# A change to a kernel

A Trainium2 kernel in raw Bass. Each change is traced through the code before it is run; then its result is given, and at the end why.

## The inputs

From the reference program:

~~~python
kernel_name = 'mk_sandwich_d1_jaxref_r8_a56e11'
_drawn_inputs = setup_inputs
def setup_inputs(seed: int=0):
    np.random.seed(seed)
    _w = jnp.asarray
    def _L0_attn_setup():
        import jax, jax.numpy as jnp
        import numpy as np
        DIM = 128
        BATCH = 4
        SEQ = 512
        key = jax.random.key(seed)
        ks = jax.random.split(key, 5)
        s = 1.0 / np.sqrt(DIM)
        x = jax.random.normal(ks[0], (BATCH, SEQ, DIM), dtype=jnp.float32)
        W_in = jax.random.uniform(ks[1], (DIM, DIM), jnp.float32, -s, s)
        b_in = jax.random.uniform(ks[2], (DIM,), jnp.float32, -s, s)
        W_out = jax.random.uniform(ks[3], (DIM, DIM), jnp.float32, -s, s)
        b_out = jax.random.uniform(ks[4], (DIM,), jnp.float32, -s, s)
        decay = jnp.float32(0.25)
        mix = jnp.float32(0.5)
        return {'x': x, 'W_in': W_in, 'b_in': b_in, 'W_out': W_out, 'b_out': b_out, 'decay': decay, 'mix': mix}
    _L0_attn_in = _L0_attn_setup()
    def _L0_ffn_setup():
        import jax, jax.numpy as jnp
        import numpy as np
        E = 8
        TOPK = 2
        D = 128
        F = 512
        B, S = (2, 64)
        def _gmm(x, W, expert_onehot):
            return jnp.einsum('te,td,edf->tf', expert_onehot, x, W)
        key = jax.random.key(seed)
        k1, k2, k3, k4, k5 = jax.random.split(key, 5)
        scale_d = 1.0 / np.sqrt(D)
        scale_f = 1.0 / np.sqrt(F)
        return {'inputs': jax.random.normal(k1, (B, S, D), jnp.float32), 'gate_kernel': jax.random.normal(k2, (D, E), jnp.float32) * scale_d, 'w0': jax.random.normal(k3, (E, D, F), jnp.float32) * scale_d, 'w1': jax.random.normal(k4, (E, D, F), jnp.float32) * scale_d, 'wo': jax.random.normal(k5, (E, F, D), jnp.float32) * scale_f}
    _L0_ffn_in = _L0_ffn_setup()
    _d = {'L0_attn_x': _L0_attn_in['x'], 'L0_attn_W_in': _L0_attn_in['W_in'], 'L0_attn_b_in': _L0_attn_in['b_in'], 'L0_attn_W_out': _L0_attn_in['W_out'], 'L0_attn_b_out': _L0_attn_in['b_out'], 'L0_attn_decay': _L0_attn_in['decay'], 'L0_attn_mix': _L0_attn_in['mix'], 'L0_ffn_gate_kernel': _L0_ffn_in['gate_kernel'], 'L0_ffn_w0': _L0_ffn_in['w0'], 'L0_ffn_w1': _L0_ffn_in['w1'], 'L0_ffn_wo': _L0_ffn_in['wo']}
    _x0 = _d['L0_attn_x']
    _d['L0_attn_x'] = jax.random.normal(jax.random.fold_in(jax.random.key(seed), 1), (8, 512, 128), dtype=_x0.dtype)
    del _x0
    return _d
def setup_inputs(seed=0):
    import zlib
    import numpy as np
    out = dict(_drawn_inputs(seed))
    spreads = {}
    factors = {}
    for name, (base, spread) in spreads.items():
        noise = np.random.default_rng([zlib.crc32(name.encode()), seed]).standard_normal(out[name].shape)
        drawn = base * np.exp(spread * noise) if base else spread * noise
        out[name] = jnp.asarray(drawn.astype(out[name].dtype))
    for name, factor in factors.items():
        out[name] = (out[name] * factor).astype(out[name].dtype)
    return out
~~~

## The kernel

This version passes the check below. Parts that the changes do not touch are left out, as marked.

~~~python
from contextlib import ExitStack
import concourse.bass as bass
from concourse import mybir
F32 = mybir.dt.float32
F32R = mybir.dt.float32r
BF16 = mybir.dt.bfloat16
I32 = mybir.dt.int32
U32 = mybir.dt.uint32
ALU = mybir.AluOpType
ACT = mybir.ActivationFunctionType
AX = mybir.AxisListType
P = 128
B, S, D = 8, 512, 128
E, F, K = 8, 512, 2
T = B * S
G = S // P
FC = F // P
EPS = 1e-5
REGION = T + P
ROW = D + 3
# ... lines 21 to 23 left out
WCOLS = E * F
W_CHUNKS = WCOLS // D
BIAS_ROWS = 96
STEP = 8
PHASES = B - 1
EARLY_TILES = STEP * 3 // 2 - (E - 1)
FULL_TILES = STEP * (PHASES - 1)
LAST_TILES = TILES - FULL_TILES
FIRST_OLD_TILES = FULL_TILES + STEP
OLD_TILES = FULL_TILES + STEP + E - 1
CLASSES = 3
ROUNDS = range(PHASES - 1)
RING = 16
Y_SLOTS = 4
ROWS = 3
REST = 6
X_LOADS = 5
# ... lines 41 to 46 stand in the diff
                    gate_in, w0_in, w1_in, wo_in, out):
    ctx = ExitStack()
    with ctx:
        def sb(name, shape, dt=F32):
            return ctx.enter_context(nc.sbuf_tensor("sb_" + name, shape, dt))
        def sem(name):
            return ctx.enter_context(nc.semaphore(name))
        def pair(name, shape, dt=F32):
            return [sb(f"{name}{n}", shape, dt) for n in range(2)]
        expert_rows = nc.dram_tensor("expert_rows", [E * REGION + SPARE * P, ROW], F32)
        pair_rows = nc.dram_tensor("pair_rows", [T * K, D], F32)
        x = sb("x", [P, B * G, D])
        w_raw = sb("w_raw", [P, 3 * WCOLS])
        w_raw_chunks = w_raw[:].rearrange("p (c d) -> p c d", d=D)
        w_parts = sb("w_parts", [P, 2 * W_CHUNKS, 2, D], F32R)
        w_inT = sb("w_inT", [P, D])
        w_outT = sb("w_outT", [P, D])
        gate = sb("gate", [P, E])
        b_in = sb("b_in", [P, 1])
        b_rows = sb("b_rows", [BIAS_ROWS, D])
        b_part = [sb(f"b_part{n}", [BIAS_ROWS, D], BF16) for n in range(3)]
        b_parts = sb("b_parts", [BIAS_ROWS, D], BF16)
        decay = sb("decay", [P, 1])
        mix = sb("mix", [P, 1])
        one_minus_mix = sb("one_minus_mix", [P, 1])
        decay_row = sb("decay_row", [P, S])
        ident = sb("ident", [P, P])
        ones_f = sb("ones_f", [P, P])
        ones_b = sb("ones_b", [P, P], BF16)
        before_b = sb("before_b", [P, P], BF16)
        eps = sb("eps", [P, 1])
        minus_half = sb("minus_half", [P, 1])
        unused = sb("unused", [P, 1])
        expert_i = sb("expert_i", [P, E], I32)
        expert_f = sb("expert_f", [P, E])
# ... lines 82 to 87 left out
        stats1, stats2, stats3 = (pair(f"stats{n}_", [P, G, 6]) for n in (1, 2, 3))
        mv1, mv2, mv3 = (pair(f"mv{n}_", [P, G, 2]) for n in (1, 2, 3))
        sd1, sd2, sd3 = (pair(f"sd{n}_", [P, G]) for n in (1, 2, 3))
        rs1, rs2, rs3 = (pair(f"rs{n}_", [P, G]) for n in (1, 2, 3))
# ... lines 92 to 95 left out
        nm1, nm3 = (pair(f"nm{n}_", [P, G]) for n in (1, 3))
        nm2 = sb("nm2", [P, B * G])
        early = sb("early", [P, 12 * S])
        mixed, hidden, xn1_flat, shifted, states, xn2T = (
            [early[:, n * S:(n + 1) * S] for n in (k, k + 1)] for k in range(0, 12, 2))
        xn1 = [flat.rearrange("p (j d) -> p j d", j=G) for flat in xn1_flat]
        w_in, w_out = (xn2T[1][:, n * D:(n + 1) * D] for n in (0, 1))
        b_rest, b_rest2 = (xn2T[1][0:BIAS_ROWS, n * D:(n + 1) * D] for n in (2, 3))
        row = [sb(f"row{n}", [P, G, ROW]) for n in range(ROWS)]
        top8 = pair("top8_", [P, G, 8])
        choice8 = pair("choice8_", [P, G, 8], U32)
        choice_f = pair("choice_f", [P, K, G])
        onehot = pair("onehot", [P, K, G, E], BF16)
        taken = pair("taken", [P, G + 1, E], BF16)
        rank_f = pair("rank_f", [P, G, E])
        place4 = pair("place4_", [P, K, G, E])
        place = [sb(f"place{n}", [P, K, G], I32) for n in range(ROWS)]
        count_i = pair("count_i", [P, E], I32)
# ... lines 114 to 139 left out
        pad_start_i = sb("pad_start_i", [P, E], I32)
        taken_rows = sb("taken_rows", [P, RING, ROW])
        y_rows = [sb(f"y_rows{n}", [P, D]) for n in range(Y_SLOTS)]
        not_first = sb("not_first", [P, PAIRS])
        tanh_gap, signed = pair("tanh_gap", [P, PAIRS]), sb("signed", [P, PAIRS])
# ... lines 145 to 150 stand in the diff
        pair_cols = G * K * D
        pairs_in = [w_raw[:, 4 * F + n * pair_cols:4 * F + (n + 1) * pair_cols] for n in range(6)]
        pairs_in += [early[:, n * pair_cols:(n + 1) * pair_cols] for n in range(2)]
        def pairs_of(first, end):
            if first >= 6:
                return early[:, (first - 6) * pair_cols:(end - 6) * pair_cols]
            return w_raw[:, 4 * F + first * pair_cols:4 * F + end * pair_cols]
        def half_of_pairs(b, k):
            return pairs_in[b].rearrange("p (j k d) -> p j k d", k=K, d=D)[:, :, k, :]
# ... lines 160 to 162 left out
        bank = [ctx.enter_context(nc.psum_tensor(f"bank{n}", [P, 512], F32)) for n in range(8)]
        p_xeT, p_l1, p_l2, p_gatedT = bank[:4]
        p_y = bank[4:6]
        p_wT = bank[5]
        def p_first(b):
            return {1: bank[4], 2: bank[3]}.get(b, bank[6])
        def p_second(b):
            return bank[5] if b == 1 else bank[7]
        def before_in(bank_of, b):
            return max([n for n in range(b) if bank_of(n) is bank_of(b)], default=-1)
        s_x = [sem(f"x_in{n}") for n in range(X_LOADS)]
        s_small, s_bias_in = sem("small_in"), sem("bias_in")
        s_w_in = [sem("w0_in"), sem("w1_in"), sem("wo_in")]
        s_w_hi, s_w0_lo, s_w1_lo = sem("w_hi"), sem("w0_lo"), sem("w1_lo")
        s_pool_const, s_pool_step, s_const = sem("pool_const"), sem("pool_step"), sem("const")
        s_wT_ps, s_wT = sem("wT_ps"), sem("wT")
        s_apart = sem("waited_apart")
        names_a = ("stats1 mv1 sd1 rs1 xn1 xn1T_ps shifted mixed hidden_ps hidden states attn_ps "
                   "nm1 nm3 stats2 mv2 sd2 rs2 x1 nm2 stats3 mv3 sd3 rs3 xn2 "
                   "xn2T_ps xn2T gate_ps top8 choice choice_f onehot taken total "
                   "rank_ps rank place4 place count late2 late3 late_rs2 late_rs3")
# ... lines 184 to 189 stand in the diff
        names_c = ("xeT_ps x_hi x_lo l1_ps l2_ps silu gated gatedT_ps gatedT y_ps y not_first y_pair "
                   "tanh signed y_weight")
        c = {n: sem("c_" + n) for n in names_c.split()}
        s_rows_in = [sem(f"tile_in{n}") for n in range(RING)]
        s_y_sent = [sem(f"y_sent{n}") for n in range(Y_SLOTS)]
        names_d = "out_end m stats mv sd rs nm normed normed_here normed_end out x1"
        d = {n: sem("d_" + n) for n in names_d.split()}
        s_pairs_in = [sem(f"pairs_in{n}") for n in range(len(GROUPS))]
        s_half_in = [sem(f"half_in{n}") for n in range(2)]
        s_out = sem("out_written")
# ... lines 200 to 207 left out
        def first_tile(p):
            return (0, EARLY_TILES)[p] if p < 2 else STEP * (p - 1)
        def tiles_of_phase(p):
            return range(first_tile(p), first_tile(p + 1) if p < PHASES else TILES)
        def w_split(n):
            size = 2 * W_CHUNKS // W_SPLITS
            return n * size, size
        def subtract_hi(eng, first, size):
            span = slice(first, first + size)
            return eng.tensor_tensor(w_parts[:, span, 1, :], w_raw_chunks[:, span],
                                     w_parts[:, span, 0, :].bitcast(F32), ALU.subtract)
        def x_tile(b, j):
            return x[:, b * G + j, :]
        def sums(n):
            return half_of_pairs(n // G, 0)[:, n % G, :]
        def slots():
            for t in range(TILES + 5):
                yield t // STEP, t % STEP, t
        def is_tile(t):
            return 0 <= t < TILES
        def is_batch(b):
            return 0 <= b < B
        block = ctx.enter_context(nc.Block())
        @block.sync
        def _(sp):
# ... lines 233 to 242 left out
            sp.dma_start(b_rows[:], b_out_in.rearrange("(o n) -> o n", o=1).broadcast_to(
                [BIAS_ROWS, D])).then_inc(s_bias_in, 16)
# ... lines 245 to 251 left out
            sp.dma_start(w_raw[:, 2 * WCOLS:].rearrange("p (e c n) -> p e c n", e=E, c=FC),
                         wo_in.rearrange("e (c p) n -> p e c n", p=P)).then_inc(s_w_in[2], 16)
            def load_tile(t):
                first = sp.value_load(tile_row_i[0:1, t:t + 1], min_val=0,
                                      max_val=E * REGION + (SPARE - 1) * P)
                sp.dma_start(taken_rows[:, t % RING, :],
                             expert_rows[bass.ds(first, P), :]).then_inc(s_rows_in[t % RING], 16)
            for p in range(PHASES + 1):
                if p == PHASES:
                    sp.wait_ge(a["count"], B)
                    for e in range(E):
                        first = sp.value_load(pad_start_i[0:1, e:e + 1], min_val=e * REGION,
                                              max_val=e * REGION + T)
                        sp.dma_start(expert_rows[bass.ds(first, P), :],
# ... lines 266 to 323 left out
        def _(pool):
            pool.memset(ident[:], 0.0)
            pool.memset(before_b[:], 1.0)
            pool.memset(ones_f[:], 1.0)
            pool.memset(ones_b[:], 1.0)
            pool.memset(pad_row[:], 0.0).then_inc(s_pool_step, 1)
            pool.wait_ge(s_pool_step, 1)
            pool.affine_select(out=ident[:], in_=ident[:], compare_op=ALU.not_equal, fill=1.0,
                               base=0, pattern=[[-1, P]], channel_multiplier=1)
            pool.affine_select(out=before_b[:], in_=before_b[:], compare_op=ALU.is_gt, fill=0.0,
                               base=0, pattern=[[1, P]], channel_multiplier=-1)
            pool.memset(pad_row[:, D:D + 1], float(NO_PAIR))
# ... lines 336 to 338 left out
            pool.iota(tile_i[:], pattern=[[P, LAST_TILES]], base=0,
                      channel_multiplier=0).then_inc(s_pool_const, 1)
            pool.wait_ge(s_pool_const, 1)
# ... lines 342 to 344 left out
            def late_power(k, late, b, mv, sd, rs):
                pool.wait_ge(a[f"mv{k}"], b + 1)
                pool.tensor_tensor(sd[:], mv[:, :, 1], eps[:].broadcast_to([P, G]),
                                   ALU.add).then_inc(a[f"late{k}"], 1)
                pool.wait_ge(a[f"late{k}"], late + 1)
                pool.tensor_tensor(rs[:], sd[:], minus_half[:].broadcast_to([P, G]),
                                   ALU.pow).then_inc(a[f"late_rs{k}"], 1)
            def rest_power():
                pool.wait_ge(rest["mv"], 1)
                pool.tensor_tensor(rest_sd[:], rest_mv[:, :, 1],
                                   eps[:].broadcast_to([P, (B - REST) * G]),
                                   ALU.add).then_inc(rest["sd"], 1)
                pool.wait_ge(rest["sd"], 1)
                pool.tensor_tensor(rest_rs[:], rest_sd[:],
                                   minus_half[:].broadcast_to([P, (B - REST) * G]),
                                   ALU.pow).then_inc(rest["rs"], 1)
            def send_row(b, n):
                if not is_batch(b):
# ... lines 363 to 366 left out
                pool.indirect_dma_start(
                    expert_rows[:, :],
                    bass.IndirectOffsetOnAxis(ap=place[b % ROWS][:, k, j:j + 1], axis=0),
                    row[b % ROWS][:, j, :], None).then_inc(
                        s_early_sent if b == 1 and j < G // 2 else s_sent[b % ROWS], 16)
            def send_y(t):
# ... lines 373 to 378 left out
                pool.indirect_dma_start(
                    pair_rows[:, :],
                    bass.IndirectOffsetOnAxis(
                        ap=y_pair[group % 2][:, t % PAIRS:t % PAIRS + 1], axis=0),
                    y_rows[slot][:], None, bounds_check=T * K - 1,
                    oob_is_err=False).then_inc(s_y_sent[slot], 16)
            def a_slot(k, s):
                b1, b2, sent = k + 4, k + 3, k + 2
# ... lines 387 to 395 stand in the diff
            def one_over_sd(g, first, end):
                pool.wait_ge(d["mv"], end)
                pool.tensor_tensor(
                    sd4[:, first * G:end * G], mv4[:, first * G:end * G, 1],
                    eps[:].broadcast_to([P, (end - first) * G]), ALU.add).then_inc(d["sd"], 1)
                pool.wait_ge(d["sd"], g + 1)
                pool.tensor_tensor(
                    rs4[:, first * G:end * G], sd4[:, first * G:end * G],
                    minus_half[:].broadcast_to([P, (end - first) * G]),
                    ALU.pow).then_inc(d["rs"], 1)
            for n in range(W_SPLITS // 2):
                pool.wait_ge(s_w_hi, n + 1)
                first, size = w_split(n)
                subtract_hi(pool, first, size // 2)
                subtract_hi(pool, first + size // 2, size // 2).then_inc(s_w0_lo, 1)
# ... lines 411 to 421 stand in the diff
                    one_over_sd(1, *SD_GROUPS[1])
                elif t == FIRST_OLD_TILES + 13:
                    one_over_sd(2, *SD_GROUPS[2])
            one_over_sd(3, *SD_GROUPS[3])
        @block.scalar
        def _(act):
            for to, of in ((decay, decay_in), (mix, mix_in)):
                act.dma_start(to[:], of.rearrange("(o n) -> o n", o=1).broadcast_to(
# ... lines 430 to 439 left out
            def normalise1(b, first, end):
# ... lines 441 to 447 left out
                for j in range(first, end):
                    last = act.activation(xn1[b % 2][:, j, :], x_tile(b, j), ACT.Identity,
                                          scale=rs[:, at + j:at + j + 1],
# ... lines 451 to 453 left out
            def shift(b):
# ... lines 455 to 457 left out
                act.activation(shifted[b % 2][:, 1:S], p_first(b)[:, 0:S - 1], ACT.Copy,
                               scale=one_minus_mix[:]).then_inc(a["shifted"], 1)
            def relu(b):
                act.wait_ge(a["hidden_ps"], b + 1)
                act.activation(hidden[b % 2], p_first(b)[:], ACT.Relu,
                               bias=b_in[:]).then_inc(a["hidden"], 1)
            def normalise3(b, first, end):
                n, to = b % 2, row[b % ROWS]
                if first == 0:
# ... lines 467 to 470 left out
                    act.activation(to[:, :, D], token2_f[:, b * G:(b + 1) * G], ACT.Copy)
                    act.wait_ge(a["nm3"], b + 1)
                for j in range(first, end):
                    last = act.activation(to[:, j, 0:D], x_tile(b, j), ACT.Identity,
                                          scale=rs3[n][:, j:j + 1], bias=nm3[n][:, j:j + 1])
                if end == G:
                    last.then_inc(a["xn2"], 1)
            def turned(b):
                act.wait_ge(a["xn2T_ps"], b + 1)
                act.activation(xn2T[b % 2], p_second(b)[:], ACT.Copy).then_inc(a["xn2T"], 1)
            def round_w(n):
                first, size = w_split(n)
                if n % (W_SPLITS // 2) == 0:
                    act.wait_ge(s_w_in[n // (W_SPLITS // 2)], 16)
                act.activation(w_parts[:, first:first + size, 0, :],
                               w_raw_chunks[:, first:first + size],
                               ACT.Copy).then_inc(s_w_hi, 1)
            def a_slot(k, s, part):
                b1, b2 = k + 4, k + 3
                if part == 0:
                    if s == 2 and is_batch(b1):
                        shift(b1)
                    elif s == 4 and is_batch(b1):
                        relu(b1)
                    elif s == 5 and is_batch(b2):
                        turned(b2)
                    elif s == 6 and is_batch(b1 + 1):
                        normalise1(b1 + 1, 1, 2)
                elif part == 1:
                    if s == 3 and is_batch(b2):
                        normalise3(b2, 0, 1)
                    elif s == 4 and is_batch(b2):
                        normalise3(b2, 3, 4)
                    elif s == 6 and is_batch(b1 + 1):
                        normalise1(b1 + 1, 2, 3)
                else:
                    if s == 3 and is_batch(b2):
                        normalise3(b2, 1, 3)
                    elif s == 5 and is_batch(b1 + 1):
                        normalise1(b1 + 1, 0, 1)
                    elif s == 6 and is_batch(b1 + 1):
                        normalise1(b1 + 1, 3, 4)
            def first_part(t):
# ... lines 514 to 519 stand in the diff
                    act.activation(silu[t % 2][:], p_l1[:], ACT.Silu).then_inc(c["silu"], 1)
            def gated_turned(t):
                if is_tile(t):
                    act.wait_ge(c["gatedT_ps"], t + 1)
                    act.activation(gatedT[t % 2][:], p_gatedT[:],
                                   ACT.Copy).then_inc(c["gatedT"], 1)
            def take_y(t):
                if is_tile(t):
# ... lines 528 to 532 left out
                    act.activation(y_rows[t % Y_SLOTS][:], p_y[t % 2][:, 0:D], ACT.Copy,
                                   scale=y_weight[group % 2][:, t % PAIRS:t % PAIRS + 1]
                                   ).then_inc(c["y"], 1)
            def tanh_of_gaps(t):
# ... lines 537 to 540 left out
                act.activation(tanh_gap[group % 2][:, 0:n], taken_rows[:, ring:ring + n, D + 2],
                               ACT.Tanh, scale=0.5).then_inc(c["tanh"], 1)
            def normalise4(g, b, first, end):
                if first == 0:
                    act.wait_ge(d["nm"], g + 1)
                for n in range(b * G + first, b * G + end):
                    last = act.activation(sums(n), sums(n), ACT.Identity,
                                          scale=rs4[:, n:n + 1], bias=nm4[:, n:n + 1])
                if end == G:
                    last.then_inc(d["normed"], 1)
            def root_last():
                last = slice((B - 1) * G, B * G)
# ... lines 553 to 555 left out
            def normalise_last():
                act.wait_ge(d["nm"], len(SD_GROUPS))
                for n in range((B - 1) * G, (B - 1) * G + G // 2):
                    last = act.activation(sums(n), sums(n), ACT.Identity,
                                          scale=rs4[:, n:n + 1], bias=nm4[:, n:n + 1])
# ... lines 561 to 564 left out
            root(1, 1, mv1, sd1)
            normalise1(1, 0, G)
            relu(0)
            shift(1)
            root(1, 2, mv1, sd1)
            normalise1(2, 0, G)
            root(2, 0, mv2, sd2)
            relu(1)
            round_w(0)
            round_w(1)
            root(3, 0, mv3, sd3)
            shift(2)
            normalise3(0, 0, G)
            round_w(2)
            turned(0)
            root(2, 1, mv2, sd2)
# ... lines 581 to 585 left out
            turned(1)
            root(1, 3, mv1, sd1)
            root(1, 4, mv1, sd1)
            root(2, 2, mv2, sd2)
            round_w(5)
            round_w(6)
            normalise1(3, 0, G)
            round_w(7)
            shift(3)
# ... lines 595 to 602 stand in the diff
                first_part(t)
                take_y(t - 4)
                tanh_of_gaps(t)
                a_slot(k, s, 0)
                gate_curve(t - 1)
# ... lines 608 to 625 left out
        def _(dve):
# ... lines 627 to 636 left out
            def constants():
                dve.wait_ge(s_pool_const, 1)
# ... lines 639 to 645 left out
                dve.tensor_scalar(decay_row[:].rearrange("p (j n) -> p j n", j=G),
                                  ones_f[:, None, :].broadcast_to([P, G, P]), decay[:], None,
                                  ALU.mult)
                dve.wait_ge(s_wT_ps, 1)
                dve.tensor_copy(w_inT[:], p_wT[:, 0:D])
                dve.tensor_copy(w_outT[:], p_wT[:, D:2 * D]).then_inc(s_wT, 1)
# ... lines 652 to 669 left out
            def mean_var(k, b, mv, of):
                wait_apart(dve, a[f"stats{k}"], b + 1)
                for j in range(G):
                    last = dve.bn_aggr(mv[b % 2][:, j, :], of[b % 2][:, j, :])
                last.then_inc(a[f"mv{k}"], 1)
# ... lines 675 to 693 left out
            def rest_sums(first, end):
                if first == 0:
                    dve.wait_ge(s_x[X_LOADS - 1], 16)
                for n in range(first, end):
                    last = dve.bn_stats(rest_stats[:, n, :], x[:, REST * G + n, :])
                if end == (B - REST) * G:
                    last.then_inc(rest["stats"], 1)
# ... lines 701 to 715 left out
            def scan(b):
                if b == 0:
                    split_bias()
                dve.wait_ge(a["hidden"], b + 1)
                dve.tensor_tensor_scan(states[b % 2], decay_row[:], hidden[b % 2], 0.0, ALU.mult,
                                       ALU.add).then_inc(a["states"], 1)
            def sums2(b):
                wait_apart(dve, a["attn_ps"], b + 1)
                for j in range(G):
                    last = dve.bn_stats(stats2[b % 2][:, j, :],
                                        p_first(b)[:, j * D:(j + 1) * D])
                last.then_inc(a["stats2"], 1)
            def residual(b):
                inverse(2, b, ROOT2, sd2, rs2)
                for j in range(G):
                    last = dve.scalar_tensor_tensor(
                        out=x_tile(b, j), in0=p_first(b)[:, j * D:(j + 1) * D],
                        scalar=rs2[b % 2][:, j:j + 1], in1=x_tile(b, j), op0=ALU.mult,
                        op1=ALU.add)
                last.then_inc(a["x1"], 1)
                minus_mean_over_sd(nm2[:, b * G:(b + 1) * G], b, mv2, rs2).then_inc(a["nm2"], 1)
            def add_nm2(b):
# ... lines 738 to 740 left out
                dve.tensor_tensor(x[:, b * G:(b + 1) * G], x[:, b * G:(b + 1) * G],
                                  nm2[:, b * G:(b + 1) * G, None].broadcast_to([P, G, D]),
                                  ALU.add).then_inc(d["x1"], 1)
            def sums3(b):
                wait_apart(dve, a["x1"], b + 1)
# ... lines 746 to 748 left out
            def offset3(b):
                inverse(3, b, ROOT3, sd3, rs3)
# ... lines 751 to 753 left out
            def top(b):
# ... lines 755 to 764 left out
                dve.tensor_tensor(row[b % ROWS][:, :, D + 2], top8[n][:, :, 1],
                                  top8[n][:, :, 0], ALU.subtract)
            def choose(b):
# ... lines 768 to 772 left out
                dve.tensor_tensor(
                    onehot[n][:].rearrange("p k j e -> p (k j) e"),
                    expert_f[:, None, :].broadcast_to([P, K * G, E]),
                    choice_f[n][:].rearrange("p k j -> p (k j)")[:, :, None].broadcast_to(
                        [P, K * G, E]), ALU.is_equal).then_inc(a["onehot"], 1)
                dve.tensor_copy(row[b % ROWS][:, :, D + 1], choice_f[n][:, 0, :])
# ... lines 779 to 786 left out
            def put(b):
                n = b % 2
                dve.wait_ge(a["rank_ps"], b + 1)
                dve.tensor_tensor(rank_f[n][:],
                                  p_second(b)[:, 0:G * E].rearrange("p (j e) -> p j e", j=G),
                                  region_f[:, None, :].broadcast_to([P, G, E]),
# ... lines 793 to 838 left out
            def experts_past(p):
# ... lines 840 to 844 left out
                done["past"] = signal(dve.tensor_tensor(
                    past[:, 0:n, 0:E], tile_f[:, 0:n, None].broadcast_to([P, n, E]),
                    ends[:, None, 1:].broadcast_to([P, n, E]), ALU.is_ge))
            def experts_of_tiles(p):
# ... lines 849 to 852 left out
                done["past_skip"] = signal(dve.tensor_tensor(
                    past_skip[:, 0:n, 0:E], past[:, 0:n, 0:E],
                    skip[:, None, :].broadcast_to([P, n, E]), ALU.mult))
            def rows_skipped(p):
# ... lines 857 to 860 left out
                dve.tensor_scalar(tile_chunk_i[:, tiles.start:tiles.stop],
                                  tile_expert[:, tiles.start:tiles.stop], float(E - 1),
                                  float(FC), ALU.min, ALU.mult)
# ... lines 864 to 910 left out
            def class_past(classes, n):
                w = classes * E
                dve.wait_ge(s_b, done["ends"])
                done["past"] = signal(dve.tensor_tensor(
                    past[:, 0:n, 0:w], tile_f[:, 0:n, None].broadcast_to([P, n, w]),
                    ends_c[:, None, 1:w + 1].broadcast_to([P, n, w]), ALU.is_ge))
            def class_of_tiles(classes, tiles):
# ... lines 918 to 922 left out
                done["past_skip"] = signal(dve.tensor_tensor(
                    past_skip[:, 0:n, 0:w], past[:, 0:n, 0:w],
                    skip_c[:, None, 0:w].broadcast_to([P, n, w]), ALU.mult))
# ... lines 926 to 936 left out
            def class_rows(classes, p):
# ... lines 938 to 947 left out
                dve.tensor_scalar(tile_chunk_i[:, tiles.start:tiles.stop], experts,
                                  float(E - 1), float(FC), ALU.min, ALU.mult)
# ... lines 950 to 953 left out
            def use_prior_tiles():
                done["clipped"] = signal(dve.tensor_scalar(
                    clipped_c[:], ends_c[:, 0:2 * E + 1], float(STEP * P), None, ALU.min))
# ... lines 957 to 981 left out
                    ALU.arith_shift_right))
                dve.wait_ge(s_b, done["tiles"])
                done["last"] = signal(dve.tensor_scalar(last_c[:, 2 * E:], tiles_i[:], float(P),
                                                        None, ALU.mult))
# ... lines 986 to 993 stand in the diff
            def a_slot(k, s, part):
                b1, b2, p = k + 4, k + 3, k + 2
                has1, has2 = is_batch(b1), is_batch(b2)
                table = 3 <= p < PHASES - 1
# ... lines 998 to 1012 left out
                if p == PHASES - 1:
# ... lines 1014 to 1017 left out
                    elif s == 2 and part == 0:
                        class_past(2, STEP)
# ... lines 1020 to 1023 left out
                    elif s == 5 and part == 0:
                        class_rows(2, p)
                    elif s == 5:
                        use_prior_tiles()
                if s == 0 and part == 0:
# ... lines 1029 to 1042 stand in the diff
                    if has2:
                        mean_var(3, b2, mv3, stats3)
                    if table:
                        expert_ends(p)
                elif s == 2 and part == 0:
# ... lines 1048 to 1052 left out
                elif s == 3 and part == 0:
                    if has2:
                        offset3(b2)
# ... lines 1056 to 1070 left out
                elif s == 6 and part == 0:
                    if has2:
                        top(b2)
                elif s == 6:
                    if has2:
                        choose(b2)
                elif s == 7 and part == 0:
                    if has1:
                        sums2(b1)
                else:
                    if has1:
                        mean_var(2, b1, mv2, stats2)
                    if has2:
                        put(b2)
            def rest_part(t):
                if is_tile(t):
                    dve.wait_ge(c["x_hi"], t + 1)
                    dve.tensor_tensor(x_lo[t % 2][:], p_xeT[:, 0:P], x_hi[t % 2][:].bitcast(F32),
                                      ALU.subtract).then_inc(c["x_lo"], 1)
            def times_gate_curve(t):
                if is_tile(t):
                    dve.wait_ge(c["silu"], t + 1)
                    dve.wait_ge(c["l2_ps"], t + 1)
                    dve.tensor_tensor(gated[t % 2][:], p_l2[:], silu[t % 2][:],
                                      ALU.mult).then_inc(c["gated"], 1)
            def pairs_of_tiles(t):
# ... lines 1097 to 1102 left out
                dve.tensor_tensor(not_first[:, 0:n], taken_rows[:, ring:ring + n, D + 1],
# ... lines 1104 to 1106 left out
                dve.tensor_tensor(y_pair[group % 2][:, 0:n], not_first[:, 0:n],
                                  taken_rows[:, ring:ring + n, D],
# ... lines 1109 to 1154 left out
            def one_over_last():
                last = slice((B - 1) * G, B * G)
# ... lines 1157 to 1180 left out
            def start1(b):
                sums1(b)
                mean_var(1, b, mv1, stats1)
            def start2(b):
                sums2(b)
                mean_var(2, b, mv2, stats2)
            def start3(b):
                sums3(b)
                mean_var(3, b, mv3, stats3)
# ... lines 1190 to 1200 left out
            residual(0)
# ... lines 1202 to 1206 left out
            residual(1)
# ... lines 1208 to 1211 left out
            mean_var(3, 1, mv3, stats3)
# ... lines 1213 to 1218 left out
            residual(2)
# ... lines 1220 to 1223 left out
            mean_var(3, 2, mv3, stats3)
            offset1(4)
            mix_rows(3)
            offset3(2)
            start1(5)
            table_start(0)
# ... lines 1230 to 1245 stand in the diff
                    table_end(1)
                elif t == 4:
                    use_tiles(1)
                    table_start(2)
# ... lines 1250 to 1252 left out
                    use_tiles(2)
                if k in ROUNDS:
                    a_slot(k, s, 0)
                times_gate_curve(t - 1)
# ... lines 1257 to 1267 stand in the diff
                if FULL_TILES - 5 <= t < FULL_TILES - 5 + B:
                    add_nm2(t - (FULL_TILES - 5))
                if t == FIRST_OLD_TILES + 6:
                    sum_pairs(0, 0)
# ... lines 1272 to 1327 left out
        def _(pe):
            pe.wait_ge(s_pool_const, 1)
            def turn_w():
                pe.wait_ge(s_small, 16 * 6)
                pe.transpose(p_wT[:, 0:D], w_in, ident[:])
                pe.transpose(p_wT[:, D:2 * D], w_out, ident[:]).then_inc(s_wT_ps, 1)
            def turn1(b):
                pe.wait_ge(a["xn1"], b + 1)
                wait(pe, a["x1"], before_in(p_first, b) + 1)
                for j in range(G):
                    last = pe.transpose(p_first(b)[:, j * P:(j + 1) * P], xn1[b % 2][:, j, :],
                                        ident[:])
# ... lines 1340 to 1342 left out
                    pe.wait_ge(s_wT, 1)
                pe.wait_ge(a["mixed"], b + 1)
                pe.matmul(p_first(b)[:], w_inT[:], mixed[b % 2], start=True,
                          stop=True).then_inc(a["hidden_ps"], 1)
# ... lines 1347 to 1356 stand in the diff
                                     stop=(j == G - 1))
                last.then_inc(a["attn_ps"], 1)
            def turn2(b):
                pe.wait_ge(a["xn2"], b + 1)
                wait(pe, a["count"], before_in(p_second, b) + 1)
                for j in range(G):
                    last = pe.transpose(p_second(b)[:, j * P:(j + 1) * P], row[b % ROWS][:, j, 0:D],
                                        ident[:])
# ... lines 1365 to 1371 left out
            def ranks(b):
                n, p_rank = b % 2, p_second(b)
                pe.wait_ge(a["total"], b + 1)
                pe.matmul(p_rank[:, G * E:(G + 1) * E], ones_b[:], taken[1 - n][:, G, :],
                          start=True, stop=True)
                if b == 1:
                    for j in (0, 1, G):
                        pe.matmul(p_rank[:, (G + 1) * E:(G + 2) * E], ones_b[:],
# ... lines 1380 to 1383 left out
                for j in range(G - 1):
                    pe.matmul(p_rank[:, (j + 1) * E:G * E], ones_b[:],
                              taken[n][:, j:j + 1, :].broadcast_to([P, G - 1 - j, E]),
                              start=False, stop=False)
                pe.matmul(p_rank[:, 0:G * E], ones_b[:],
                          taken[n][:, G:G + 1, :].broadcast_to([P, G, E]), start=False,
                          stop=True).then_inc(a["rank_ps"], 1)
            def a_slot(k, s, part):
                b1, b2 = k + 4, k + 3
                if part == 0:
                    if s == 5 and is_batch(b1):
                        times_w_out(b1)
                    elif s == 7 and is_batch(b2):
                        ranks(b2)
                else:
                    if s == 1 and is_batch(b1):
                        turn1(b1)
                    elif s == 3 and is_batch(b1):
                        times_w_in(b1)
                    elif s == 4 and is_batch(b2):
                        turn2(b2)
                    elif s == 5 and is_batch(b2):
                        times_gate(b2)
# ... lines 1407 to 1412 stand in the diff
                w_hi, w_lo = (w_parts[:, bass.ds(first_chunk, FC), part, :] for part in (0, 1))
                pe.matmul(to, x_hi, w_hi, start=True, stop=False)
                pe.matmul(to, x_lo, w_hi, start=False, stop=False)
                return pe.matmul(to, x_hi, w_lo, start=False, stop=True)
            chunks = {}
            def chunk_of(t):
                if is_tile(t):
# ... lines 1420 to 1422 left out
                    chunks[t] = pe.value_load(tile_chunk_i[0:1, t:t + 1], min_val=0,
                                              max_val=(E - 1) * FC)
            def two_layers(t):
                if not is_tile(t):
                    return
                if t == 0:
                    pe.wait_ge(s_w_hi, W_SPLITS)
                    pe.wait_ge(s_w0_lo, W_SPLITS // 2)
                n = t % 2
# ... lines 1432 to 1438 stand in the diff
            def turn_gated(t):
                if not is_tile(t):
                    return
                pe.wait_ge(c["gated"], t + 1)
                wait(pe, c["gatedT"], t)
                if t == 0:
                    pe.wait_ge(a["x1"], 3)
                for n in range(FC):
                    last = pe.transpose(p_gatedT[:, n * P:(n + 1) * P],
                                        gated[t % 2][:, n * P:(n + 1) * P], ident[:])
                last.then_inc(c["gatedT_ps"], 1)
            def last_layer(t):
                if not is_tile(t):
                    return
                if t == 0:
                    pe.wait_ge(s_w_in[2], 16)
                    pe.wait_ge(a["x1"], 2)
# ... lines 1456 to 1458 left out
                wait(pe, c["y"], t - 1)
                for n in range(FC):
                    wo = w_raw_chunks[:, bass.ds(chunks[t] + (2 * W_CHUNKS + n), 1), :]
                    last = pe.matmul(p_y[t % 2][:, 0:D], gatedT[t % 2][:, n * P:(n + 1) * P],
# ... lines 1463 to 1470 stand in the diff
            times_w_in(1)
            turn1(2)
            times_w_out(1)
            turn2(0)
            times_gate(0)
            times_w_in(2)
            ranks(0)
            times_w_out(2)
            turn2(1)
            times_gate(1)
            ranks(1)
            turn1(3)
            times_w_in(3)
            turn2(2)
            times_gate(2)
            times_w_out(3)
            ranks(2)
            for k, s, t in slots():
# ... lines 1489 to 1494 stand in the diff
                turn_gated(t - 2)
                last_layer(t - 3)
                a_slot(k, s, 1)
_INS = ["L0_attn_x", "L0_attn_W_in", "L0_attn_b_in", "L0_attn_W_out", "L0_attn_b_out",
        "L0_attn_decay", "L0_attn_mix", "L0_ffn_gate_kernel", "L0_ffn_w0", "L0_ffn_w1",
        "L0_ffn_wo"]
def kernel(**inputs):
# ... lines 1502 to 1512 left out
    out = nc.dram_tensor("out_dram", (B, S, D), F32, kind="ExternalOutput").ap()
# ... lines 1514 to 1516 left out
~~~

## The check

Each version is built for the chip and then run in the instruction-level simulator with its race detector on. The run must end, and the outputs must be finite and agree with the reference within bounds. A version can fail by a data race, a semaphore race, a deadlock, NaN or inf, wrong values, a read of memory that it has not written, or a refusal by the build. The simulator fills memory that was never written with NaN and refuses most reads of bytes that still belong to an earlier tile. The race detector takes semaphore waits and drains, with what follows from them, as order. Queue order serves between TensorE's matmuls and transposes, except in the row-tile case below; on another engine it does not order a compute instruction's write after an earlier compute instruction's read, whatever the distance. It also counts as data races, when nothing orders them, two engines on one PSUM bank and 32-partition quadrant, reads included; two matmuls from different row tiles of one tiling mode into one bank and quadrant; and two Pool instructions in which different Q7 cores both read or both write the same 16 partitions, the cores being counted from each operand's start partition. A wait on an engine's compute instruction covers its earlier compute instructions. Most reads of SBUF or PSUM bytes last written under another tensor's name are refused, padding included.

## Change 1, to the kernel above

~~~diff
--- before.py
+++ after.py
@@ -41,6 +41,7 @@
 PAIRS = 4
 ROOT2, ROOT3 = 3, 3
 W_SPLITS = 8
+FULL_TILES_W1 = 5
 GROUPS = ((0, 2), (2, 4), (4, 6), (6, 7), (7, 8))
 SD_GROUPS = ((0, 2), (2, 4), (4, 6), (6, 7), (7, 8))
 def sandwich_kernel(nc, x_in, w_in_in, b_in_in, w_out_in, b_out_in, decay_in, mix_in,
@@ -145,6 +146,7 @@
         y_weight = pair("y_weight", [P, PAIRS])
         y_pair = pair("y_pair", [P, PAIRS], I32)
         x_hi, x_lo = pair("x_hi", [P, P], F32R), pair("x_lo", [P, P], F32R)
+        x_full = pair("x_full", [P, P])
         gatedT = pair("gatedT", [P, F])
         silu = [w_raw[:, n * F:(n + 1) * F] for n in (0, 1)]
         gated = [w_raw[:, n * F:(n + 1) * F] for n in (2, 3)]
@@ -184,6 +186,7 @@
         a = {n: sem("a_" + n) for n in names_a.split()}
         s_sent = [sem(f"rows_sent{n}") for n in range(ROWS)]
         rest = {n: sem("rest_" + n) for n in "stats mv sd rs nm".split()}
+        s_x_full = sem("x_full")
         s_early_sent = sem("early_rows_sent")
         s_spare, s_pads = sem("spare_rows"), sem("pads")
         s_b, s_table = sem("table_step"), sem("table")
@@ -387,9 +390,7 @@
                 if s < G:
                     send_row(sent, K * s)
                     send_row(sent, K * s + 1)
-                if s == 0 and b2 == ROOT2:
-                    late_power(2, 0, b2, mv2[b2 % 2], sd2[b2 % 2], rs2[b2 % 2])
-                elif s == 1 and is_batch(b2) and b2 >= ROOT3:
+                if s == 1 and is_batch(b2) and b2 >= ROOT3:
                     late_power(3, b2 - ROOT3, b2, mv3[b2 % 2], sd3[b2 % 2], rs3[b2 % 2])
                 elif s == 7 and is_batch(b1) and b1 >= ROOT2:
                     late_power(2, b1 - ROOT2, b1, mv2[b1 % 2], sd2[b1 % 2], rs2[b1 % 2])
@@ -411,11 +412,12 @@
             for b in (0, 1):
                 for n in range(K * G):
                     send_row(b, n)
+            late_power(2, 0, ROOT2, mv2[ROOT2 % 2], sd2[ROOT2 % 2], rs2[ROOT2 % 2])
             for k, s, t in slots():
+                if t == STEP + 1:
+                    rest_power()
                 a_slot(k, s)
                 send_y(t - 4)
-                if t == STEP + 3:
-                    rest_power()
                 if t == FIRST_OLD_TILES + 9:
                     one_over_sd(0, *SD_GROUPS[0])
                 elif t == FIRST_OLD_TILES + 11:
@@ -514,6 +516,9 @@
                 if is_tile(t):
                     act.wait_ge(c["xeT_ps"], t + 1)
                     act.activation(x_hi[t % 2][:], p_xeT[:, 0:P], ACT.Copy).then_inc(c["x_hi"], 1)
+                    if t < FULL_TILES_W1:
+                        act.activation(x_full[t % 2][:], p_xeT[:, 0:P],
+                                       ACT.Copy).then_inc(s_x_full, 1)
             def gate_curve(t):
                 if is_tile(t):
                     act.wait_ge(c["l1_ps"], t + 1)
@@ -595,8 +600,8 @@
             root(3, 2, mv3, sd3)
             normalise3(2, 0, G)
             root(1, 5, mv1, sd1)
+            turned(2)
             relu(3)
-            turned(2)
             act.activation(unused[:], eps[:], ACT.Silu)
             normalise1(4, 0, G)
             for k, s, t in slots():
@@ -986,8 +991,7 @@
             def split_rest(first, end):
                 for n in range(first, end):
                     start, size = w_split(W_SPLITS // 2 + n // 2)
-                    if n % 2 == 0:
-                        dve.wait_ge(s_w_hi, W_SPLITS // 2 + n // 2 + 1)
+                    dve.wait_ge(s_w_hi, W_SPLITS // 2 + n // 2 + 1)
                     last = subtract_hi(dve, start + n % 2 * size // 2, size // 2)
                 if end == W_SPLITS:
                     last.then_inc(s_w1_lo, 1)
@@ -1029,14 +1033,11 @@
                     if table:
                         full_tiles(p)
                 elif s == 0 and k == 0:
-                    sums2(b2)
-                    mean_var(2, b2, mv2, stats2)
+                    residual(b2)
                 elif s == 0:
                     if has2:
                         residual(b2)
                 elif s == 1 and part == 0:
-                    if k == 0:
-                        residual(b2)
                     if has2:
                         sums3(b2)
                 elif s == 1:
@@ -1230,16 +1231,17 @@
             table_end(0)
             use_tiles(0)
             scan(3)
-            split_rest(0, 2)
             top(2)
             choose(2)
-            split_rest(2, 4)
+            start2(3)
             put(2)
             offset1(5)
             for k, s, t in slots():
                 rest_part(t)
                 if t == 0:
-                    split_rest(4, 8)
+                    split_rest(0, 2)
+                elif t == 1:
+                    split_rest(2, 4)
                 elif t == 2:
                     table_start(1)
                 elif t == 3:
@@ -1257,11 +1259,13 @@
                 pairs_of_tiles(t)
                 if k in ROUNDS:
                     a_slot(k, s, 1)
-                if t == STEP - 1:
+                if 2 <= t < 6:
+                    split_rest(t + 2, t + 3)
+                if t == STEP - 2:
                     rest_sums(0, G)
+                elif t == STEP - 1:
+                    rest_sums(G, 2 * G)
                 elif t == STEP:
-                    rest_sums(G, 2 * G)
-                elif t == STEP + 2:
                     rest_mean_var()
                 elif t == STEP + 4:
                     rest_offset()
@@ -1347,10 +1351,11 @@
             def times_w_out(b):
                 if b == 0:
                     pe.wait_ge(s_const, 8)
-                pe.wait_ge(a["states"], b + 1)
+                pe.wait_ge(a["hidden"], b + 1)
                 pe.matmul(p_first(b)[:], ones_b[0:BIAS_ROWS, :],
                           b_parts[:, None, :].broadcast_to([BIAS_ROWS, G, D]), start=True,
                           stop=False)
+                pe.wait_ge(a["states"], b + 1)
                 for j in range(G):
                     last = pe.matmul(p_first(b)[:, j * D:(j + 1) * D],
                                      states[b % 2][:, j * P:(j + 1) * P], w_outT[:], start=False,
@@ -1407,6 +1412,8 @@
             def turn_tile(t):
                 if is_tile(t):
                     pe.wait_ge(s_rows_in[t % RING], 16 * (t // RING + 1))
+                    if 0 < t <= FULL_TILES_W1:
+                        pe.wait_ge(s_x_full, t)
                     pe.transpose(p_xeT[:, 0:P], taken_rows[:, t % RING, 0:D],
                                  ident[:]).then_inc(c["xeT_ps"], 1)
             def layer(to, x_hi, x_lo, first_chunk):
@@ -1432,7 +1439,13 @@
                 wait(pe, c["silu"], t)
                 layer(p_l1[:], x_hi[n][:], x_lo[n][:], chunks[t]).then_inc(c["l1_ps"], 1)
                 wait(pe, c["gated"], t)
-                if t == 0:
+                if t < FULL_TILES_W1:
+                    pe.wait_ge(s_x_full, t + 1)
+                    pe.matmul(p_l2[:], x_full[n][:],
+                              w_raw_chunks[:, bass.ds(chunks[t] + W_CHUNKS, FC), :],
+                              start=True, stop=True).then_inc(c["l2_ps"], 1)
+                    return
+                if t == FULL_TILES_W1:
                     pe.wait_ge(s_w1_lo, 1)
                 layer(p_l2[:], x_hi[n][:], x_lo[n][:],
                       chunks[t] + W_CHUNKS).then_inc(c["l2_ps"], 1)
@@ -1463,8 +1476,12 @@
                                      wo.rearrange("p o d -> p (o d)"), start=(n == 0),
                                      stop=(n == FC - 1))
                 last.then_inc(c["y_ps"], 1)
+            def fill(bank, n):
+                for _ in range(n):
+                    pe.matmul(bank[:], ones_b[:], ones_b[:, None, :].broadcast_to([P, FC, P]),
+                              start=True, stop=True)
+            turn_w()
             turn1(0)
-            turn_w()
             times_w_in(0)
             turn1(1)
             times_w_out(0)
@@ -1489,6 +1506,9 @@
                 if is_tile(t - 1):
                     pe.wait_ge(c["x_lo"], t)
                 turn_tile(t)
+                if t == 0:
+                    pe.wait_ge(a["x1"], 3)
+                    fill(p_y[0], 2)
                 two_layers(t - 1)
                 a_slot(k, s, 0)
                 chunk_of(t)
~~~

### Trace

1. The diff, in order.
   - New constant `FULL_TILES_W1 = 5`.
   - New SBUF pair `x_full`, fp32 [128, 128]. New semaphore `s_x_full`.
   - Pool: `late_power(2, 0, ...)` for batch 3 moves ahead of the slots. `rest_power` moves from t = 11 to t = 9.
   - ACT `first_part`: a second copy from `p_xeT` (bank 0) to `x_full[t % 2]` for t < 5, incrementing `s_x_full`. `turned(2)` moves ahead of `relu(3)`.
   - DVE: `split_rest` waits on every trip and its calls are spread over t = 0..5. `start2(3)` moves ahead of the slots. `residual(3)` moves to slot 0. `rest_sums` and `rest_mean_var` move earlier.
   - PE: the bias matmul of `times_w_out` now waits for `hidden` instead of `states`. `turn_tile` waits on `s_x_full`. `two_layers` uses one fp32 matmul for t < 5. `fill` writes bank 4. `turn_w` goes first.

2. Space and operands. `x_full` adds 2 × 512 B = 1 KiB per partition. The large tensors are `x` 16 KiB, `w_raw` 48 KiB, `w_parts` 64 KiB and `early` 24 KiB, with about 25 KiB more in `taken_rows`, `row`, `gatedT` and the like. That sits well below 208 KiB, although the small unprinted tensors are not counted. The new matmul has an fp32 stationary [128, 128], a moving operand of 4 × 128 = 512 columns and a 512-column output, which is one bank. `chunks[t]` is at most 28, so with `W_CHUNKS` = 32 the slice ends at chunk 64 of 96. Legal.

3. Pool's early `late_power(2, 0, 3)` waits for `mv2` ≥ 4. Could this be a cycle? DVE gives the fourth `mv2` in `start2(3)`, which needs `attn_ps` ≥ 4. PE issues `times_w_out(3)` after `times_gate(2)`, and it needs `hidden` 4 and `states` 4. ACT now runs `turned(2)`, which needs `xn2T_ps` 3. PE issues `turn2(2)` before `times_w_out(3)`, and it needs `xn2` 3 from the earlier `normalise3(2, 0, G)` and `count` 1. ACT then runs `relu(3)`, and `times_w_in(3)` is already issued. On DVE, `scan(3)`, `top(2)` and `choose(2)` precede `start2(3)`, and `top(2)` needs only `times_gate(2)`. `ranks(2)` then feeds `put(2)`. No cycle shows in the printed lines.

4. Buffers of that move: `stats2[1]` is rewritten by `sums2(3)`. Its last reader, `mean_var(2, 1)`, released ACT's `root(2, 1)`, on which `residual(1)` depends, so the read is ordered before the write. `late2` counts stay 1, then 2 from `b1 - ROOT2` = 1. This holds.

5. `split_rest`: t = 0 gives (0, 2), t = 1 gives (2, 4), and t = 2, 3, 4, 5 give (4, 5), (5, 6), (6, 7), (7, 8). All eight pieces are covered, and only the last increments `s_w1_lo` to 1. PE asks for it in `two_layers(5)`, issued in slot 6. DVE reaches the increment in slot 5, and `times_gate_curve(4)` there needs `l2_ps` 5 from PE's slot 5. No cycle.

6. Who writes the fp32 w1 that the new matmul reads? The wait `pe.wait_ge(s_w_hi, W_SPLITS)` at t = 0 covers ACT's `round_w(4)`, which waited for `s_w_in[1]`. `silu` and `gated` use columns 0..2047, inside w0, while w1 begins at 4096. The bytes are present and intact during tiles 0..4.

7. `x_full` reuse: tile 2 rewrites `x_full[0]` after `xeT_ps` ≥ 3. The transpose of tile 2 is issued after `two_layers(0)` in slot 1, so the wait covers the matmul that read it. Tile 4 follows the same pattern.

8. Bank 0 against the next transpose: `turn_tile(t)` waits for `s_x_full` ≥ t for t = 1..5, and ACT increments it five times, for tiles 0..4. PE therefore never overwrites `p_xeT` during the added ACT read. That closes PE against ACT.

9. Does the added ACT read meet any other reader of bank 0? ACT issues
   `act.activation(x_hi[t % 2][:], p_xeT[:, 0:P], ACT.Copy).then_inc(c["x_hi"], 1)`
   and then
   `act.activation(x_full[t % 2][:], p_xeT[:, 0:P], ACT.Copy).then_inc(s_x_full, 1)`.
   DVE's `rest_part(t)` does `dve.wait_ge(c["x_hi"], t + 1)` and then a subtract with `p_xeT[:, 0:P]` as input. At t = 0 the value `x_hi` = 1 releases DVE exactly when ACT's first copy ends. ACT's second copy starts at the same point, on the same bank, across all four quadrants.

10. Is there an order in either direction? DVE has no wait on `s_x_full`; its only waiters are PE's `turn_tile` and `two_layers`. ACT has no wait between its two copies, and nothing there names `x_lo`. The waits on `s_x_full` and `x_lo` come together only at PE, after both reads. The pair is unordered for tile 0 and likewise for tiles 1 to 4. The Trainium skill (PSUM page) states that ScalarE and VectorE on one bank and quadrant collide even when both read, with error 1004 and wrong data. The check counts this as a data race.

11. Remaining places. `fill` writes bank 4 after `x1` ≥ 3, which covers `residual(1)`, the last reader of batch 1's `p_first`. `last_layer(0)` follows in PE order. The bias matmul starts after `hidden`, so `relu` has finished reading the bank. Whether `s_const` ≥ 8 covers `b_parts` rests on lines left out. `turn_w` writes bank 5 with its own `s_small` wait. `rest_power` at slot 9 waits for DVE's slot 8, with no printed return dependency.

12. Forecast: the unordered ACT and DVE reads of `p_xeT` in bank 0 are the fault. They arise already for tile 0, and no wait separates them on any schedule. No deadlock or build refusal is visible before them, so a data race is expected first.

Verdict before the run: it fails with a data race (chance of passing: 4 in 100).

### Result

The version failed with a data race.

~~~text
PsumBankConflict: PSUM bank conflict (core 0): DVE READ(bank0) and the earlier Activation READ(bank0) both use PSUM bank 0, partitions 0-31, and nothing orders them: the earlier instruction is Activation instruction #75 and engine DVE is only synchronized with Activation instructions through #74.
Prior Instruction I-1999 : ACT Activation out=[dt.float32@sb_x_full0_set:[[128, 128], [1, 128]]] in=[dt.float32@bank0_set:[[512, 128], [1, 128]], 0, 1, 0] func=ActivationFunctionType.Copy  update:S[x_full]++1
Current Instruction I-3138 : DVE TensorTensor wait:S[c_x_hi]>=1 out=[dt.float32r@sb_x_lo0_set:[[128, 128], [1, 128]]] in=[dt.float32@bank0_set:[[512, 128], [1, 128]], dt.float32@sb_x_hi0_set:[[128, 128], [1, 128]]] op=AluOpType.subtract  update:S[c_x_lo]++1
~~~

## Trying a fix

Steps 9 and 10 found this. DVE instruction I-3138 waits only for `c_x_hi` >= 1, which is Activation #74, while I-1999, Activation #75, still reads bank 0 into `x_full`. A repair must make DVE's subtract wait for that second copy, for each of tiles 0 to 4.

~~~diff
--- before.py
+++ after.py
@@ -1087,4 +1087,6 @@
                 if is_tile(t):
                     dve.wait_ge(c["x_hi"], t + 1)
+                    if t < FULL_TILES_W1:
+                        dve.wait_ge(s_x_full, t + 1)
                     dve.tensor_tensor(x_lo[t % 2][:], p_xeT[:, 0:P], x_hi[t % 2][:].bitcast(F32),
                                       ALU.subtract).then_inc(c["x_lo"], 1)
~~~

ACT's second copy now ends before DVE's subtract begins, and PE's existing wait on `x_lo` keeps the next transpose after both. ACT raises `s_x_full` to t + 1 for tile t without needing `x_lo` of that tile, so no cycle arises, and the count ends at 5, as the guard allows. The remaining risk is a second fault in the moved DVE and Pool work of the slots, part of which rests on left-out lines. Chance of passing: 87 in 100.

The patched version passed the check.

The run confirms that the added wait orders DVE's subtract after both copies in the simulator; the patched version was not run on a chip. The patch cures the fault. A wait in DVE on the second copy is not the only possible repair, although the text before the patch says that a repair must make DVE wait for it: an ACT wait for `x_lo` ≥ t + 1 before the second copy would order the pair the other way round. Issuing the `x_full` copy before the `x_hi` copy would serve too, since the `x_hi` wait would cover both. Neither alternative was run. The moved hunks passed together, with none tested alone.

## Why change 1 failed

The rule comes from the message and the check: two engines on one bank and quadrant conflict, reads included. Before the change, the `x_hi` copy was ACT's only printed read of that bank for the tile, and DVE's `x_hi` wait covered it.

A chip would be exposed too. The PSUM page of the Trainium skill gives ScalarE-read with VectorE-read on one bank and quadrant as raising `PSUM_COLLISION` on 20 of 20 executes, mostly with wrong data. This kernel on a chip: not run.

The trace in hindsight. The forecast was right. Step 9 decided it, by placing DVE's release at the end of ACT's first copy while the second copy follows on the same bank; step 10 holds as well. Step 3 leans on left-out waits of `top` and `mix_rows`, step 4 on the left-out body of `inverse`, and step 11 leaves `s_const` and `b_parts` open. The patched version keeps the early `late_power`, `start2(3)`, `fill`, the earlier bias matmul and the five tiles of step 5, and it ran to its end with no race or deadlock found. That bears those steps out together for the check, though it does not show the left-out lines on which they rest.

To carry over. When a second ScalarE read of a PSUM bank is added after the instruction whose semaphore releases VectorE onto that bank, check that the new read and VectorE's access are ordered, in either direction. Two unordered reads by different engines in one bank and quadrant already conflict.
